# Four-layer graph attention forward pass over a batch of eight items

A Trainium2 kernel in raw Bass, and a series of changes to it. Each change is traced through the code, then its result is given.

The kernel loads the weights and turns five of them once, computes the first item's layer 0 projections before the loop, and then runs `nc.Fori(0, B)` over the items, preparing the next item's layer 0 at the end of each trip. The tensor engine runs projections, scores, turns and value products; the vector and scalar engines evacuate PSUM and, with the Pool engine, do the softmax, bias and normalisation work; SP issues the DMAs. Each q and k projection is split into two fp16 parts, which SP stacks by DMA into `q_cat` and `k_cat` so that one 128-row matmul forms the whole product. Most uses of the PSUM banks are handed out by the `Ring` objects, and many SBUF views share the bytes of `pt` at different times. The engines are ordered by counted semaphores; `clear_semaphores` resets those in the list `batch_sems`, followed by an all-engine barrier.

## The inputs

The reference program's inputs, by name, type and shape:

~~~text
x: float32 [8, 1024, 256]
adj: float32 [8, 1024, 1024]
L0_gnn_W_q: float32 [256, 256]
L0_gnn_b_q: float32 [256]
L0_gnn_W_k: float32 [256, 256]
L0_gnn_b_k: float32 [256]
L0_gnn_W_v: float32 [256, 256]
L0_gnn_b_v: float32 [256]
L0_gnn_w_g: float32 [512]
L0_gnn_b_g: float32 []
L1_gnn_fc_w: float32 [256, 256]
L1_gnn_fc_b: float32 [256]
L1_gnn_q_w: float32 [1, 256]
L1_gnn_q_b: float32 [1]
L1_gnn_k_w: float32 [1, 256]
L1_gnn_k_b: float32 [1]
L2_gnn_Wq: float32 [256, 256]
L2_gnn_bq: float32 [256]
L2_gnn_Wk: float32 [256, 256]
L2_gnn_bk: float32 [256]
L2_gnn_Wv: float32 [256, 256]
L2_gnn_bv: float32 [256]
L2_gnn_Wo: float32 [256, 256]
L2_gnn_bo: float32 [256]
L2_gnn_g1: float32 [256]
L2_gnn_b1: float32 [256]
L2_gnn_g2: float32 [256]
L2_gnn_b2: float32 [256]
L2_gnn_Wf1: float32 [256, 1024]
L2_gnn_bf1: float32 [1024]
L2_gnn_Wf2: float32 [1024, 256]
L2_gnn_bf2: float32 [256]
L3_gnn_Wq: float32 [256, 256]
L3_gnn_bq: float32 [256]
L3_gnn_Wk: float32 [256, 256]
L3_gnn_bk: float32 [256]
L3_gnn_Wv: float32 [256, 256]
L3_gnn_bv: float32 [256]
L3_gnn_Wo: float32 [256, 256]
L3_gnn_bo: float32 [256]
L3_gnn_gamma: float32 [256]
L3_gnn_beta: float32 [256]
~~~

## The kernel

This version passes the check below. Parts that the changes do not touch are left out, as marked.

~~~python
from contextlib import ExitStack
import concourse.bass as bass
from concourse import mybir
P = 128
B, N, D = 8, 1024, 256
H = 8
HD = D // H
F = 4 * D
NT = N // P
DC = D // P
FC = F // P
HG = 4
UNITS = H * NT
GROUPS = UNITS // 8
PAIRS = GROUPS // 2
HALF = 512
LAG = 3
PROBS = 4
SCALE = float(HD) ** -0.5
LN_EPS = 1e-5
LOG_EPS = 1e-9
ADJ_MIN = 1e-8
NEG_INF = -1e9
LEAK = 0.01
BIG = 3.0e38
ALU = mybir.AluOpType
ACT = mybir.ActivationFunctionType
F32 = mybir.dt.float32
F16 = mybir.dt.float16
STACK = [0, 2, 3]
LAST_STEP = 8 * (GROUPS - 1) + 22
class Ring:
    def __init__(self, banks):
        self.banks, self.index, self.owner, self.nth, self.count = banks, {}, [], [], {"act": 0, "dve": 0}
    def add(self, key, owner):
        self.index[key] = len(self.owner)
        self.owner.append(owner)
        self.count[owner] += 1
        self.nth.append(self.count[owner])
    def bank(self, key):
        return self.index[key] % self.banks
    def filled(self, key):
        return self.index[key] + 1
    def wait_free(self, eng, key, emptied):
        k = self.index[key] - self.banks
        if k >= 0:
            eng.wait_ge(emptied[self.owner[k]], self.nth[k])
def turn_ring():
    ring = Ring(3)
    def attention(a):
        for s in range(LAST_STEP + 1):
            u = s - LAG
            if 0 <= u < UNITS:
                ring.add((a, "P", u, 0), "act")
                ring.add((a, "P", u, 1), "act" if a == 1 else "dve")
            if s >= 20 and (s - 20) % 8 == 0:
                ring.add((a, "O", (s - 20) // 8), "dve")
            if a and s >= 29 and (s - 29) % 16 == 0:
                ring.add((a, "T", (s - 29) // 16), "act")
            if a and s >= 30 and (s - 30) % 16 == 0:
                ring.add((a, "W", (s - 30) // 16), "dve")
    attention(0)
    for t in range(NT):
        ring.add(("gat", t, 0), "act")
        ring.add(("gat", t, 1), "dve")
    attention(1)
    attention(2)
    return ring
def projections(ring, layer):
    for i in range(4):
        ring.add((layer, "xT", i), "act" if layer == 2 or i % 2 == 0 else "dve")
    if layer == 0:
        for i in range(2):
            ring.add((0, "c", i), "act")
    for i in range(8):
        ring.add((layer, "qk", i), "act")
    for i in range(4):
        ring.add((layer, "v", i), "dve")
def first_ring():
    ring = Ring(4)
    projections(ring, 0)
    return ring
def dense_ring():
    ring = Ring(4)
    for i in range(4):
        ring.add((1, "xT", i), "act" if i % 2 == 0 else "dve")
    for i in range(4):
        ring.add((1, "feat", i), "dve")
    for i in range(4):
        ring.add((1, "featT", i), "act")
    for i in range(2):
        ring.add((1, "k", i), "act")
    projections(ring, 2)
    for i in range(4):
        ring.add(("ffn", "xT", i), "act")
    for i in range(2 * FC):
        ring.add(("ffn", "up", i), "act")
    for i in range(4):
        ring.add(("ffn", "down", i), "dve")
    projections(ring, 3)
    projections(ring, 0)
    return ring
COLS = {}
_at = 0
for _name, _n in (("bq0", DC), ("bk0", DC), ("bq1", DC), ("bk1", DC), ("bq2", DC), ("bk2", DC), ("g1", DC),
                  ("b1", DC), ("g2", DC), ("b2", DC), ("bf1", FC), ("fcb", DC), ("kw", DC), ("wgc", DC),
                  ("bg", 1), ("qb", 1), ("kb", 1), ("sbq0", DC), ("sbq1", DC), ("sbq2", DC),
                  ("log_eps", 1), ("minus_half", NT)):
    COLS[_name] = _at
    _at += _n
NCOLS = _at
def graph_layers(nc, t):
    ctx = ExitStack()
    def sb(name, shape, dt=F32):
        return ctx.enter_context(nc.sbuf_tensor(name, shape, dt))
    def sem(name):
        return ctx.enter_context(nc.semaphore(name))
    ident = sb("ident", [P, P])
    vec = sb("vec", [P, NCOLS])
    w_qkv = [sb(f"w_qkv{a}", [P, 3, DC, D]) for a in range(3)]
    w_o = [None] + [sb(f"w_o{a}", [P, DC, D]) for a in (1, 2)]
    w_fc = sb("w_fc", [P, DC, D])
    w_up = sb("w_up", [P, DC, F])
    w_down = sb("w_down", [P, FC, D])
    rows = sb("rows", [P, 11, D])
    R_BV, R_BO, R_BF2, R_GAMMA, R_BETA, R_WGA, R_FCB, R_QW = (0, 1, 2), (None, 3, 4), 5, 6, 7, 8, 9, 10
    wide = sb("wide", [P, 2, DC, P])
    x_sb = sb("x_sb", [P, NT, D])
    ring_adj = sb("ring_adj", [P, 4, N])
    pt = sb("pt", [P, 2, 8, NT, P])
    probs = sb("probs", [P, PROBS, N])
    q_cat = sb("q_cat", [P, H, N], F16)
    k_cat = sb("k_cat", [P, H, N], F16)
    v_sb = sb("v_sb", [P, NT, D])
    col_row = sb("col_row", [P, N])
    small = sb("small", [P, 256])
    o_turned = sb("o_turned", [P, 2 * P])
    o_nat = sb("o_nat", [P, 2, D])
    o_T = sb("o_T", [P, DC, 2 * P])
    flat = pt[:, :, :, :, :].rearrange("p a b c d -> p (a b c d)")
    xT = flat[:, 0:DC * N].rearrange("p (c n) -> p c n", c=DC)
    x_next = ring_adj[:, 0:2, :].rearrange("p s (t d) -> p (s t) d", d=D)
    normed = flat[:, 2048:4096].rearrange("p (t d) -> p t d", t=NT)
    qk_f32 = flat[:, 4096:6144].rearrange("p (i n) -> p i n", i=4)
    parts = flat[:, 6144:10240].bitcast(F16).rearrange("p (w s g n) -> p w s g n", w=2, s=2, g=2)
    products = flat[:, 2048:4096].rearrange("p (t d) -> p t d", t=NT)
    featT = flat[:, 10240:12288].rearrange("p (c n) -> p c n", c=DC)
    gat_pt = flat[:, 12288:14336].rearrange("p (b m n) -> p b m n", b=2, m=NT)
    act_up = flat[:, 8192:16384].rearrange("p (f n) -> p f n", f=FC)
    sums, gated = small[:, 0:64], small[:, 64:128]
    low, low2 = small[:, 128:136], small[:, 136:144]
    recip = small[:, 144:152]
    row_add = small[:, 152:160]
    stats = small[:, 160:208].rearrange("p (t s) -> p t s", t=NT)
    mean_var = small[:, 208:224].rearrange("p (t s) -> p t s", t=NT)
    var_eps, rstd = small[:, 224:232], small[:, 232:240]
    low_units = sb("low_units", [P, PROBS])
    bank_sc = ctx.enter_context(nc.psum_tensor("bank_sc", [P, 4, HALF], F32))
    bank_tr = ctx.enter_context(nc.psum_tensor("bank_tr", [P, 3, HALF], F32))
    bank_o = ctx.enter_context(nc.psum_tensor("bank_o", [P, 2 * P], F32))
    def col(name, c=0):
        return vec[:, COLS[name] + c:COLS[name] + c + 1]
    raw = flat.rearrange("p (w c n) -> p w c n", c=DC, n=D)
    turned = [(t["L1_gnn_fc_w"], w_fc[:, :, :]), (t["L3_gnn_Wq"], w_qkv[2][:, 0]), (t["L3_gnn_Wk"], w_qkv[2][:, 1]),
              (t["L3_gnn_Wv"], w_qkv[2][:, 2]), (t["L3_gnn_Wo"], w_o[2][:, :, :])]
    w_in, id_zero, id_ready, w_turned, w_copied, consts = (sem("w_in"), sem("id_zero"), sem("id_ready"),
                                                           sem("w_turned"), sem("w_copied"), sem("consts"))
    chunks = lambda ap: ap.rearrange("(c p) n -> p c n", p=P)
    columns = [("bq0", "L0_gnn_b_q"), ("bk0", "L0_gnn_b_k"), ("bq1", "L2_gnn_bq"), ("bk1", "L2_gnn_bk"),
               ("bq2", "L3_gnn_bq"), ("bk2", "L3_gnn_bk"), ("g1", "L2_gnn_g1"), ("b1", "L2_gnn_b1"),
               ("g2", "L2_gnn_g2"), ("b2", "L2_gnn_b2"), ("bf1", "L2_gnn_bf1"), ("fcb", "L1_gnn_fc_b")]
    on_rows = [(R_BV[0], "L0_gnn_b_v"), (R_BV[1], "L2_gnn_bv"), (R_BV[2], "L3_gnn_bv"), (R_BO[1], "L2_gnn_bo"),
               (R_BO[2], "L3_gnn_bo"), (R_BF2, "L2_gnn_bf2"), (R_GAMMA, "L3_gnn_gamma"), (R_BETA, "L3_gnn_beta"),
               (R_FCB, "L1_gnn_fc_b")]
    loads = [(raw[:, i], chunks(w)) for i, (w, _) in enumerate(turned)]
    loads += [(w_qkv[0][:, i], chunks(t["L0_gnn_W_" + n])) for i, n in enumerate("qkv")]
    loads += [(w_qkv[1][:, i], chunks(t["L2_gnn_W" + n])) for i, n in enumerate("qkv")]
    loads += [(w_o[1][:, :, :], chunks(t["L2_gnn_Wo"])), (w_up[:, :, :], chunks(t["L2_gnn_Wf1"])),
              (w_down[:, :, :], chunks(t["L2_gnn_Wf2"]))]
    for name, source in columns:
        n = t[source].shape[0] // P
        loads.append((vec[:, COLS[name]:COLS[name] + n], t[source].rearrange("(c p) -> p c", p=P)))
    loads.append((vec[:, COLS["kw"]:COLS["kw"] + DC], t["L1_gnn_k_w"].rearrange("a (c p) -> p (a c)", p=P)))
    loads.append((vec[:, COLS["wgc"]:COLS["wgc"] + DC], t["L0_gnn_w_g"][D:2 * D].rearrange("(c p) -> p c", p=P)))
    loads += [(rows[:, r], t[source].partition_broadcast(P)) for r, source in on_rows]
    loads += [(rows[:, R_WGA], t["L0_gnn_w_g"][0:D].partition_broadcast(P)),
              (rows[:, R_QW], t["L1_gnn_q_w"].rearrange("a d -> (a d)").partition_broadcast(P)),
              (col("bg"), t["L0_gnn_b_g"].partition_broadcast(P)), (col("qb"), t["L1_gnn_q_b"].partition_broadcast(P)),
              (col("kb"), t["L1_gnn_k_b"].partition_broadcast(P))]
    with nc.allow_non_contiguous_dma(reason="small vectors, once"), nc.Block() as block:
        @block.sync
        def _(sp):
            for dst, src in loads:
                sp.dma_start(dst, src).then_inc(w_in, 16)
            sp.wait_ge(w_in, 16 * len(loads))
        @block.gpsimd
        def _(pool):
            pool.memset(ident[:, :], 0.0).then_inc(id_zero, 1)
            pool.wait_ge(id_zero, 1)
            pool.affine_select(out=ident[:, :], in_=ident[:, :], compare_op=ALU.not_equal, fill=1.0, base=0,
                               pattern=[[-1, P]], channel_multiplier=1).then_inc(id_ready, 1)
        @block.tensor
        def _(pe):
            pe.wait_ge(id_ready, 1)
            pe.wait_ge(w_in, 16 * len(loads))
            for i in range(len(turned)):
                if i >= 4:
                    pe.wait_ge(w_copied, i - 3)
                for ci in range(DC):
                    for co in range(DC):
                        last = pe.transpose(bank_sc[:, i % 4, (ci * DC + co) * P:(ci * DC + co + 1) * P],
                                            raw[:, i, co, ci * P:(ci + 1) * P], ident[:, :])
                last.then_inc(w_turned, 1)
        @block.vector
        def _(dve):
            dve.wait_ge(w_in, 16 * len(loads))
            for a in range(3):
                dve.tensor_scalar(vec[:, COLS[f"sbq{a}"]:COLS[f"sbq{a}"] + DC],
                                  vec[:, COLS[f"bq{a}"]:COLS[f"bq{a}"] + DC], SCALE, None, ALU.mult).then_inc(consts, 1)
            dve.memset(col("log_eps"), LOG_EPS).then_inc(consts, 1)
            dve.memset(vec[:, COLS["minus_half"]:COLS["minus_half"] + NT], -0.5).then_inc(consts, 1)
            for w, name in enumerate(("wgc", "kw")):
                for c in range(DC):
                    dve.tensor_copy(wide[:, w, c], col(name, c).to_broadcast([P, P])).then_inc(consts, 1)
            for i, (_, dst) in enumerate(turned):
                dve.wait_ge(w_turned, i + 1)
                dve.tensor_copy(dst, bank_sc[:, i % 4, :].rearrange("p (c n) -> p c n", c=DC)).then_inc(w_copied, 1)
            dve.wait_ge(w_copied, len(turned))
            dve.wait_ge(consts, 9)
    turn, dense = turn_ring(), dense_ring()
    x_in, x_res_in = sem("x_in"), sem("x_res_in")
    adj_in = [sem(f"adj_in{i}") for i in range(4)]
    cat_in = [sem(f"cat_in{g}") for g in range(2)]
    y_out = sem("y_out")
    pe_dense, pe_scores, pe_turn, pe_pv = sem("pe_dense"), sem("pe_scores"), sem("pe_turn"), sem("pe_pv")
    dense_free = {"act": sem("dense_free_act"), "dve": sem("dense_free_dve")}
    turn_free = {"act": sem("turn_free_act"), "dve": sem("turn_free_dve")}
    v_low, v_gate, v_parts, v_x, v_rowadd, v_own = (sem("v_low"), sem("v_gate"), sem("v_parts"), sem("v_x"),
                                                    sem("v_rowadd"), sem("v_own"))
    v_stats, v_normed, v_leaky = sem("v_stats"), sem("v_normed"), sem("v_leaky")
    a_exp, a_ln, a_o, a_line = sem("a_exp"), sem("a_ln"), sem("a_o"), sem("a_line")
    p_clip, p_own, p_bias, p_rstd, p_y = sem("p_clip"), sem("p_own"), sem("p_bias"), sem("p_rstd"), sem("p_y")
    batch_sems = [x_in, x_res_in, *adj_in, *cat_in, y_out, pe_dense, pe_scores, pe_turn, pe_pv, *dense_free.values(),
                  *turn_free.values(), v_low, v_gate, v_parts, v_x, v_rowadd, v_own, v_stats, v_normed, v_leaky,
                  a_exp, a_ln, a_o, a_line, p_clip, p_own, p_bias, p_rstd, p_y]
    X_DONE = [GROUPS, GROUPS + NT, GROUPS + NT + PAIRS, GROUPS + NT + 2 * PAIRS, GROUPS + NT + 3 * PAIRS]
    exps_before = [0, UNITS + NT, 2 * UNITS + NT]
    v_low_before = exps_before
    pvs_before = [0, GROUPS + NT, 2 * GROUPS + NT]
    def unit(u):
        p, g, n, j = u // 16, u // 8 % 2, u // 4 % 2, u % 4
        return p, g, n, HG * g + j, 2 * p + n
    def turned_by(a, group, owner):
        return max(turn.nth[turn.index[(a, "P", u, i)]] for u in range(8 * group, 8 * group + 8) for i in range(2)
                   if turn.owner[turn.index[(a, "P", u, i)]] == owner)
    class Stage:
        def __init__(self, ring, parts, stacks, rowadd, adj, ln, own, bias):
            self.ring, self.parts, self.stacks, self.rowadd = ring, parts, stacks, rowadd
            self.adj, self.ln, self.own, self.bias = adj, ln, own, bias
    before_loop = Stage(first_ring(), parts=0, stacks=0, rowadd=0, adj=0, ln=0, own=0, bias=0)
    in_loop = Stage(dense, parts=16, stacks=2, rowadd=1, adj=4 * NT // 4 - 1, ln=NT - 2 + NT, own=NT - 2,
                    bias=3 * NT - 2)
    def sp_load_adj(sp, item, i):
        sp.dma_start(ring_adj[:, i % 4, :], t["adj"][item, (i % NT) * P:(i % NT + 1) * P, :].rearrange(
            "o p m -> p (o m)")).then_inc(adj_in[i % 4], 16)
    def x_of(item):
        return t["x"][item].rearrange("o (t p) d -> p (o t) d", p=P)
    def sp_stack_parts(sp, parts_before):
        for g in range(2):
            for w, (cat, order) in enumerate(((q_cat, (0, 0, 1, 1)), (k_cat, (0, 1, 0, 1)))):
                sp.wait_ge(v_parts, parts_before + 4 * g + 2 * w + 2)
                for j in range(HG):
                    for r, part in enumerate(order):
                        sp.dma_start(cat[32 * r:32 * r + 32, HG * g + j, :], parts[32 * j:32 * j + 32, w, part, g, :]
                                     ).then_inc(cat_in[g], 16)
    STACK_DMAS = 32
    def sp_layer0(sp, item, st):
        sp_load_adj(sp, item, 2)
        sp_load_adj(sp, item, 3)
        sp.wait_ge(pe_dense, st.ring.filled((0, "xT", 3)))
        sp.wait_ge(v_rowadd, st.rowadd + 1)
        sp_load_adj(sp, item, 0)
        sp_load_adj(sp, item, 1)
        sp_stack_parts(sp, st.parts)
    def sp_layer0_end(sp, st):
        for i in range(4):
            sp.wait_ge(adj_in[i], 16 * (st.adj + 1))
        for g in range(2):
            sp.wait_ge(cat_in[g], 16 * STACK_DMAS * (st.stacks + 1))
        sp.wait_ge(x_res_in, 16)
    def pool_soul_bias(pool, n, ln, own):
        tile = ring_adj[:, n % 4, :]
        pool.wait_ge(a_ln, ln)
        pool.tensor_tensor(tile, tile, col_row[:, :], ALU.add).then_inc(p_own, 1)
        pool.wait_ge(p_own, own)
        pool.tensor_scalar(tile, tile, row_add[:, n:n + 1], None, ALU.add).then_inc(p_bias, 1)
    def pool_layer0(pool, st):
        pool.wait_ge(dense_free["act"], st.ring.nth[st.ring.index[(0, "c", 1)]])
        pool.wait_ge(v_rowadd, st.rowadd + 1)
        for n in range(2):
            pool_soul_bias(pool, n, st.ln + n + 1, st.own + n + 1)
    def pe_bank(pe, ring, key):
        ring.wait_free(pe, key, dense_free)
        return bank_sc[:, ring.bank(key), :]
    def pe_turn_x(pe, ring, layer, src, ready=None):
        for i in range(4):
            if ready is not None:
                ready(i // 2)
            out = pe_bank(pe, ring, (layer, "xT", i))
            for q in range(4):
                last = pe.transpose(out[:, q * P:(q + 1) * P],
                                    src[:, 4 * (i // 2) + q, (i % 2) * P:(i % 2 + 1) * P], ident[:, :])
            last.then_inc(pe_dense, 1)
    def pe_xT_there(pe, ring, layer, halves=(0, 1)):
        for h in halves:
            for i in (2 * h, 2 * h + 1):
                k = ring.index[(layer, "xT", i)]
                pe.wait_ge(dense_free[ring.owner[k]], ring.nth[k])
    def pe_product(pe, ring, key, lhs, rhs, chunks=DC):
        out = pe_bank(pe, ring, key)
        for c in range(chunks):
            last = pe.matmul(out, lhs(c), rhs(c), start=(c == 0), stop=(c == chunks - 1))
        last.then_inc(pe_dense, 1)
    def pe_rows_product(pe, ring, key, lhs, rhs, chunks=DC):
        out = pe_bank(pe, ring, key)
        for n in range(2):
            for c in range(chunks):
                last = pe.matmul(out[:, n * D:(n + 1) * D], lhs(n, c), rhs(c), start=(c == 0), stop=(c == chunks - 1))
        last.then_inc(pe_dense, 1)
    def pe_project(pe, ring, a):
        layer, w = STACK[a], w_qkv[a]
        for i in range(8):
            g, m, h = i // 4, i // 2 % 2, i % 2
            pe_product(pe, ring, (layer, "qk", i), lambda c: w[:, m, c, g * P:(g + 1) * P],
                       lambda c: xT[:, c, h * HALF:(h + 1) * HALF])
        for i in range(4):
            pe_rows_product(pe, ring, (layer, "v", i), lambda n, c: xT[:, c, (2 * i + n) * P:(2 * i + n + 1) * P],
                            lambda c: w[:, 2, c, :])
    def pe_layer0_start(pe, st):
        pe.wait_ge(x_in, 16)
        pe_turn_x(pe, st.ring, 0, x_next)
        pe_xT_there(pe, st.ring, 0)
        for i in range(2):
            pe_product(pe, st.ring, (0, "c", i), lambda c: wide[:, 0, c, :],
                       lambda c: xT[:, c, i * HALF:(i + 1) * HALF])
    def act_evacuate(act, ring, key, dst, func=ACT.Copy, **kw):
        act.wait_ge(pe_dense, ring.filled(key))
        act.activation(dst, bank_sc[:, ring.bank(key), :], func, **kw).then_inc(dense_free["act"], 1)
    def act_take_xT(act, ring, layer, gain=None, shift=None):
        for i in range(4):
            if ring.owner[ring.index[(layer, "xT", i)]] == "act":
                h, c = i // 2, i % 2
                dst = xT[:, c, h * HALF:(h + 1) * HALF]
                if gain is None:
                    act_evacuate(act, ring, (layer, "xT", i), dst)
                else:
                    act_evacuate(act, ring, (layer, "xT", i), dst, ACT.Identity, bias=col(shift, c), scale=col(gain, c))
    def act_take_qk(act, ring, a, parts_before):
        for i in range(8):
            g, m = i // 4, i // 2 % 2
            if i >= 4:
                act.wait_ge(v_parts, parts_before + i - 3)
            bias = col(f"bk{a}", g) if m else col(f"sbq{a}", g)
            act_evacuate(act, ring, (STACK[a], "qk", i), qk_f32[:, i % 4, :], ACT.Identity, bias=bias,
                         scale=1.0 if m else SCALE)
    def act_layer0_start(act, st):
        act_take_xT(act, st.ring, 0)
        for i in range(2):
            act_evacuate(act, st.ring, (0, "c", i), col_row[:, i * HALF:(i + 1) * HALF])
    def act_layer0_end(act, st):
        act_take_qk(act, st.ring, 0, st.parts)
        for n in range(2):
            act.wait_ge(adj_in[n], 16 * (st.adj + 1))
            act.activation(ring_adj[:, n, :], ring_adj[:, n, :], ACT.Ln, bias=col("log_eps")).then_inc(a_ln, 1)
    class Own:
        def __init__(self, dve):
            self.dve, self.n = dve, 0
        def mark(self, ins):
            self.n += 1
            ins.then_inc(v_own, 1)
        def wait(self):
            self.dve.wait_ge(v_own, self.n)
        def link(self, ins):
            self.mark(ins)
            self.wait()
    def dve_take_xT(dve, ring, layer):
        for i in range(4):
            if ring.owner[ring.index[(layer, "xT", i)]] == "dve":
                h, c = i // 2, i % 2
                dve.wait_ge(pe_dense, ring.filled((layer, "xT", i)))
                dve.tensor_copy(xT[:, c, h * HALF:(h + 1) * HALF], bank_sc[:, ring.bank((layer, "xT", i)), :]
                                ).then_inc(dense_free["dve"], 1)
    def dve_row_sums(dve, own, src, r, add):
        for n in range(NT):
            own.mark(dve.tensor_tensor_reduce(products[:, n, :], src[:, n, :], rows[:, r, :], 1.0, 0.0, ALU.mult,
                                              ALU.add, low[:, n:n + 1]))
        own.wait()
        dve.tensor_scalar(row_add, low, add, None, ALU.add).then_inc(v_rowadd, 1)
    def dve_split_qk(dve, own, ring, a):
        for i in range(8):
            g, m, h = i // 4, i // 2 % 2, i % 2
            dve.wait_ge(dense_free["act"], ring.nth[ring.index[(STACK[a], "qk", i)]])
            hi, lo = (parts[:, m, s, g, h * HALF:(h + 1) * HALF] for s in range(2))
            own.link(dve.tensor_copy(hi, qk_f32[:, i % 4, :]))
            dve.tensor_tensor(lo, qk_f32[:, i % 4, :], hi, ALU.subtract).then_inc(v_parts, 1)
    def dve_take_rows(dve, ring, key, i, r):
        dve.wait_ge(pe_dense, ring.filled(key))
        dve.tensor_tensor(v_sb[:, 2 * i:2 * i + 2, :],
                          bank_sc[:, ring.bank(key), :].rearrange("p (n d) -> p n d", n=2),
                          rows[:, r:r + 1, :].to_broadcast([P, 2, D]), ALU.add).then_inc(dense_free["dve"], 1)
    def dve_layer0_start(dve, own, st):
        dve_take_xT(dve, st.ring, 0)
        dve.wait_ge(x_in, 16)
        dve_row_sums(dve, own, x_next, R_WGA, col("bg"))
    def dve_layer0_end(dve, own, st):
        dve_split_qk(dve, own, st.ring, 0)
        for i in range(4):
            dve_take_rows(dve, st.ring, (0, "v", i), i, R_BV[0])
    with nc.Block() as block:
        @block.sync
        def _(sp):
            sp.dma_start(x_next, x_of(slice(0, 1))).then_inc(x_in, 16)
            sp.dma_start(x_sb[:, :, :], x_of(slice(0, 1))).then_inc(x_res_in, 16)
            sp_layer0(sp, slice(0, 1), before_loop)
            sp_layer0_end(sp, before_loop)
        @block.gpsimd
        def _(pool):
            pool_layer0(pool, before_loop)
        @block.tensor
        def _(pe):
            pe_layer0_start(pe, before_loop)
            pe_project(pe, before_loop.ring, 0)
        @block.scalar
        def _(act):
            act.preload_act_table_set("natural_log_exp_and_others")
            act_layer0_start(act, before_loop)
            act_layer0_end(act, before_loop)
        @block.vector
        def _(dve):
            own = Own(dve)
            dve_layer0_start(dve, own, before_loop)
            dve_layer0_end(dve, own, before_loop)
    def clear_semaphores():
        for s in batch_sems:
            nc.sync.sem_clear(s)
        nc.all_engine_barrier()
    clear_semaphores()
    with nc.Fori(0, B) as b:
        next_item = bass.ds((b + 1) % B, 1)
        with nc.Block() as block:
            @block.sync
            def _(sp):
# ... lines 453 to 466 left out
                sp.wait_ge(v_low, 2 * UNITS + NT + 48)
                sp.dma_start(x_next, x_of(next_item)).then_inc(x_in, 16)
                sp.wait_ge(v_low, 3 * UNITS + NT)
                sp_layer0(sp, next_item, in_loop)
                sp.wait_ge(v_normed, 3 * NT)
                sp.dma_start(x_sb[:, :, :], x_of(next_item)).then_inc(x_res_in, 16)
                sp.wait_ge(p_y, NT)
                sp.dma_start(t["out"][bass.ds(b, 1)].rearrange("o (t p) d -> p (o t) d", p=P), normed
                             ).then_inc(y_out, 16)
                sp_layer0_end(sp, in_loop)
                sp.wait_ge(y_out, 16)
            @block.gpsimd
            def _(pool):
                def clip(i):
                    tile = ring_adj[:, i % 4, :]
                    pool.wait_ge(adj_in[i % 4], 16 * (i // 4))
                    pool.tensor_scalar(tile, tile, ADJ_MIN, None, ALU.max).then_inc(p_clip, 1)
                def bias(i):
                    tile = ring_adj[:, i % 4, :]
                    if i < NT:
                        pool_soul_bias(pool, i, i - 1, i - 1)
                        return
                    pool.wait_ge(adj_in[i % 4], 16 * (i // 4))
                    if i < 2 * NT:
                        pool.tensor_scalar(tile, tile, 1.0, -NEG_INF, ALU.subtract, ALU.mult).then_inc(p_bias, 1)
                    else:
                        pool.tensor_scalar(tile, tile, 2.0, -1.0, ALU.mult, ALU.add).then_inc(p_bias, 1)
                def reciprocal_std(n):
                    pool.wait_ge(v_stats, n + 1)
                    pool.tensor_tensor(rstd, var_eps, vec[:, COLS["minus_half"]:COLS["minus_half"] + NT], ALU.pow
                                       ).then_inc(p_rstd, 1)
# ... lines 498 to 516 left out
            def _(pe):
                def scores(a, u):
                    p, g, n, h, tile = unit(u)
                    if a and u % 8 == 0 and u < 16:
                        pe.wait_ge(cat_in[g], 16 * STACK_DMAS * a)
                    if a and u == 0:
                        k = dense.index[(STACK[a], "qk", 7)]
                        pe.wait_ge(dense_free["act"], dense.nth[k])
                        pe.wait_ge(dense_free["dve"], dense.nth[dense.index[(STACK[a], "v", 3)]])
                    if u >= 2:
                        pe.wait_ge(v_low, v_low_before[a] + u - 1)
                    for h2 in range(2):
                        last = pe.matmul(bank_sc[:, 2 * (u % 2) + h2, :], q_cat[:, h, tile * P:(tile + 1) * P],
                                         k_cat[:, h, h2 * HALF:(h2 + 1) * HALF], start=True, stop=True)
                    last.then_inc(pe_scores, 1)
                def turn_probs(key, src, slot):
                    for i in range(2):
                        turn.wait_free(pe, (*key, i), turn_free)
                        for q in range(4):
                            last = pe.transpose(bank_tr[:, turn.bank((*key, i)), q * P:(q + 1) * P],
                                                src[:, (4 * i + q) * P:(4 * i + q + 1) * P], ident[:, :])
                        last.then_inc(pe_turn, 1)
                def attention(a, meanwhile=None):
                    for s in range(LAST_STEP + 1):
# ... lines 541 to 551 left out
                        if 0 <= group < GROUPS:
# ... lines 553 to 566 left out
                            if NT - 1 in tiles:
                                last.then_inc(pe_pv, 1)
                        if s == LAST_STEP - 4 and meanwhile:
                            meanwhile()
                        if s >= 20 and (s - 20) % 8 == 0:
# ... lines 572 to 575 left out
                            for n in range(2):
                                last = pe.transpose(bank_tr[:, turn.bank(key), n * P:(n + 1) * P],
                                                    o_turned[:, n * P:(n + 1) * P], ident[:, :])
                            last.then_inc(pe_turn, 1)
                        if a and s >= 29 and (s - 29) % 16 == 0:
                            pair = (s - 29) // 16
# ... lines 582 to 585 left out
                            for c in range(DC):
                                for n in range(2):
                                    last = pe.transpose(bank_tr[:, turn.bank(key), (2 * c + n) * P:(2 * c + n + 1) * P],
                                                        o_nat[:, n, c * P:(c + 1) * P], ident[:, :])
                            last.then_inc(pe_turn, 1)
                        if a and s >= 30 and (s - 30) % 16 == 0:
                            pair = (s - 30) // 16
# ... lines 593 to 595 left out
                            for n in range(2):
                                for c in range(DC):
                                    last = pe.matmul(bank_tr[:, turn.bank(key), n * D:(n + 1) * D],
                                                     o_T[:, c, n * P:(n + 1) * P], w_o[a][:, c, :],
                                                     start=(c == 0), stop=(c == DC - 1))
                            last.then_inc(pe_turn, 1)
                attention(0)
                pe.wait_ge(v_x, X_DONE[0])
# ... lines 604 to 608 left out
                for i in range(4):
                    c, h = i // 2, i % 2
                    pe_product(pe, dense, (1, "featT", i), lambda k: w_fc[:, k, c * P:(c + 1) * P],
                               lambda k: xT[:, k, h * HALF:(h + 1) * HALF])
                pe.wait_ge(dense_free["act"], dense.nth[dense.index[(1, "featT", 3)]])
                for i in range(2):
                    pe_product(pe, dense, (1, "k", i), lambda c: wide[:, 1, c, :],
                               lambda c: featT[:, c, i * HALF:(i + 1) * HALF])
                for s in range(NT + 1):
# ... lines 618 to 621 left out
                    if n >= 0:
# ... lines 623 to 625 left out
                        if n == 0:
                            pe.wait_ge(dense_free["dve"], dense.nth[dense.index[(1, "feat", 3)]])
                            pe.wait_ge(dense_free["act"], dense.nth[dense.index[(1, "k", 1)]])
                        if n >= 4:
                            pe.wait_ge(v_x, X_DONE[0] + n - 3)
                        for m in range(NT):
                            last = pe.matmul(bank_sc[:, n % 4, 0:D], gat_pt[:, n % 2, m, :], v_sb[:, m, :],
                                             start=(m == 0), stop=(m == NT - 1))
                        last.then_inc(pe_pv, 1)
                pe_turn_x(pe, dense, 2, normed, lambda h: pe.wait_ge(v_normed, 4 * (h + 1)))
                pe_xT_there(pe, dense, 2)
# ... lines 637 to 640 left out
                for i in range(2 * FC):
                    f, h = i // 2, i % 2
                    pe_product(pe, dense, ("ffn", "up", i), lambda c: w_up[:, c, f * P:(f + 1) * P],
                               lambda c: xT[:, c, h * HALF:(h + 1) * HALF])
                pe.wait_ge(dense_free["act"], dense.nth[dense.index[("ffn", "up", 2 * FC - 1)]])
                for i in range(4):
                    pe_rows_product(pe, dense, ("ffn", "down", i),
# ... lines 648 to 655 left out
            def _(act):
                def log(i):
                    tile = ring_adj[:, i % 4, :]
                    if i < NT:
                        if i >= 4:
                            act.wait_ge(adj_in[i % 4], 16 * (i // 4))
                        act.activation(tile, tile, ACT.Ln, bias=col("log_eps")).then_inc(a_ln, 1)
                    else:
                        act.wait_ge(p_clip, i - 3 * NT + 1)
                        act.activation(tile, tile, ACT.Ln).then_inc(a_ln, 1)
                def take_turned(key, dst):
                    act.wait_ge(pe_turn, turn.filled(key))
                    act.activation(dst, bank_tr[:, turn.bank(key), :], ACT.Copy).then_inc(turn_free["act"], 1)
                def attention(a, meanwhile=None):
                    first = STACK[a] * NT
                    for s in range(LAST_STEP + 1):
                        u = s - LAG
                        if 0 <= u < UNITS:
                            group = u // 8
                            if u % 8 == 0 and group >= 2:
                                act.wait_ge(pe_pv, pvs_before[a] + group - 1)
                            for i in range(2 if a == 1 else 1):
                                take_turned((a, "P", u, i), pt[:, group % 2, u % 8, 4 * i:4 * i + 4, :])
# ... lines 679 to 685 left out
                        if s >= 18 and (s - 18) % 8 == 0 and s < 8 * GROUPS + 18:
                            group = (s - 18) // 8
                            act.wait_ge(pe_pv, pvs_before[a] + group + 1)
                            if group >= 1:
                                act.wait_ge(pe_turn, turn.filled((a, "O", group - 1)))
                            act.activation(o_turned[:, :], bank_o[:, :], ACT.Copy).then_inc(a_o, 1)
                        if s == LAST_STEP - 4 and meanwhile:
                            meanwhile()
                        if a and s >= 29 and (s - 29) % 16 == 0:
                            pair = (s - 29) // 16
                            if pair >= 1:
                                act.wait_ge(pe_turn, turn.filled((a, "W", pair - 1)))
                            take_turned((a, "T", pair), o_T[:, :, :].rearrange("p c n -> p (c n)"))
                act.preload_act_table_set("natural_log_exp_and_others")
# ... lines 700 to 708 left out
                act.wait_ge(v_rowadd, 1)
                act.wait_ge(dense_free["act"], dense.nth[dense.index[(1, "k", 1)]])
                for s in range(NT + 2):
                    if s < NT:
                        if s >= PROBS:
                            act.wait_ge(pe_turn, turn.filled(("gat", s - PROBS, 1)))
                        act.activation(probs[:, s % PROBS, :], col_row[:, :], ACT.Identity,
                                       bias=row_add[:, s:s + 1]).then_inc(a_line, 1)
# ... lines 717 to 722 left out
                    if n >= 0:
                        if n >= 2:
                            act.wait_ge(pe_pv, GROUPS + n - 1)
                        take_turned(("gat", n, 0), gat_pt[:, n % 2, 0:4, :])
                act_take_xT(act, dense, 2, "g1", "b1")
# ... lines 728 to 742 left out
            def _(dve):
                own = Own(dve)
                link = own.link
                def biased(a, u):
                    p, g, n, h, tile = unit(u)
                    dve.wait_ge(pe_scores, a * UNITS + u + 1)
                    if g == 0 and u % 16 in (0, 4):
                        i = STACK[a] * NT + tile
# ... lines 751 to 754 left out
                    if u >= PROBS:
                        dve.wait_ge(pe_turn, turn.filled((a, "P", u - PROBS, 1)))
                    dve.tensor_tensor_reduce(probs[:, u % PROBS, :], bank_sc[:, 2 * (u % 2):2 * (u % 2) + 2, :],
                                             ring_adj[:, tile % 4, :], -1.0, BIG, ALU.add, ALU.min,
                                             low_units[:, u % PROBS:u % PROBS + 1]).then_inc(v_low, 1)
                def gate(u):
                    p, g, n, h, tile = unit(u)
                    dve.wait_ge(a_exp, exps_before[1] + u + 1)
                    dve.scalar_tensor_tensor(out=probs[:, u % PROBS, :], in0=ring_adj[:, tile % 4, :],
                                             scalar=5.0 / 3.0, in1=probs[:, u % PROBS, :], op0=ALU.add,
                                             op1=ALU.mult, accum_out=gated[:, u:u + 1]).then_inc(v_gate, 1)
                def finish(a, group):
# ... lines 767 to 778 left out
                    key = (a, "O", group)
                    dve.wait_ge(pe_turn, turn.filled(key))
                    ins = dve.tensor_tensor(
                        o_nat[:, :, g * P:(g + 1) * P].rearrange("p n (j d) -> p n j d", j=HG),
# ... lines 783 to 789 left out
                def project_out(a, pair):
                    key = (a, "W", pair)
                    xs = x_sb[:, 2 * pair:2 * pair + 2, :]
                    if pair:
                        row_stats(range(2 * pair - 2, 2 * pair))
                    link(dve.tensor_tensor(xs, xs, rows[:, R_BO[a]:R_BO[a] + 1, :].to_broadcast([P, 2, D]), ALU.add))
                    dve.wait_ge(pe_turn, turn.filled(key))
                    dve.tensor_tensor(xs, xs, bank_tr[:, turn.bank(key), :].rearrange("p (n d) -> p n d", n=2),
                                      ALU.add).then_inc(turn_free["dve"], 1)
                    dve.wait_ge(turn_free["dve"], turn.nth[turn.index[key]])
                    dve.sem_inc(v_x, 1)
                def take_turned(key, dst):
                    dve.wait_ge(pe_turn, turn.filled(key))
                    dve.tensor_copy(dst, bank_tr[:, turn.bank(key), :].rearrange("p (m n) -> p m n", n=P)
                                    ).then_inc(turn_free["dve"], 1)
# ... lines 805 to 822 left out
                def row_stats(tiles):
                    for i in tiles:
                        own.mark(dve.bn_stats(stats[:, i, :], x_sb[:, i, :]))
                    own.wait()
                    for i in tiles:
                        own.mark(dve.bn_aggr(mean_var[:, i, :], stats[:, i, :]))
                def norm(n, rest):
                    row_stats(rest)
                    own.wait()
                    dve.tensor_scalar(var_eps, mean_var[:, :, 1], LN_EPS, None, ALU.add).then_inc(v_stats, 1)
                    dve.wait_ge(p_rstd, n + 1)
                    for i in range(NT):
                        dve.tensor_scalar(normed[:, i, :], x_sb[:, i, :], mean_var[:, i, 0:1], rstd[:, i:i + 1],
                                          ALU.subtract, ALU.mult).then_inc(v_normed, 1)
                    dve.wait_ge(v_normed, (n + 1) * NT)
# ... lines 838 to 895 left out
INPUTS = ["x", "adj", "L0_gnn_W_q", "L0_gnn_b_q", "L0_gnn_W_k", "L0_gnn_b_k", "L0_gnn_W_v", "L0_gnn_b_v",
# ... lines 897 to 901 left out
def kernel(**inputs):
# ... lines 903 to 907 left out
    for name in INPUTS:
# ... lines 909 to 912 left out
        tensors[name] = nc.dram_tensor(f"in_{name}", a.shape, mybir.dt.from_np(a.dtype), kind="ExternalInput").ap()
    tensors["out"] = nc.dram_tensor("out_0", (B, N, D), F32, kind="ExternalOutput").ap()
# ... lines 915 to 917 left out
~~~

## The check

Each version is built for the chip and then run in the instruction-level simulator with its race detector on. The run must end, and the outputs must be finite and agree with the reference within bounds. A version can fail by a data race (a PSUM bank conflict among them), a semaphore race, a deadlock, NaN or inf, wrong values, a read of memory that it has not written, or a refusal by the build. The simulator fills memory that was never written with NaN and refuses most reads of bytes that still belong to an earlier tile.

## Change 1, to the kernel above

~~~diff
--- before.py
+++ after.py
@@ -137,6 +137,7 @@
     o_turned = sb("o_turned", [P, 2 * P])
     o_nat = sb("o_nat", [P, 2, D])
     o_T = sb("o_T", [P, DC, 2 * P])
+    spill = nc.dram_tensor("spill", (2, 2, 2, P, N), F16, kind="Internal").ap()
     flat = pt[:, :, :, :, :].rearrange("p a b c d -> p (a b c d)")
     xT = flat[:, 0:DC * N].rearrange("p (c n) -> p c n", c=DC)
     x_next = ring_adj[:, 0:2, :].rearrange("p s (t d) -> p (s t) d", d=D)
@@ -228,6 +229,7 @@
             dve.wait_ge(w_copied, len(turned))
             dve.wait_ge(consts, 9)
     turn, dense = turn_ring(), dense_ring()
+    parts_out = [sem("q_parts_out"), sem("k_parts_out")]
     x_in, x_res_in = sem("x_in"), sem("x_res_in")
     adj_in = [sem(f"adj_in{i}") for i in range(4)]
     cat_in = [sem(f"cat_in{g}") for g in range(2)]
@@ -240,7 +242,7 @@
     v_stats, v_normed, v_leaky = sem("v_stats"), sem("v_normed"), sem("v_leaky")
     a_exp, a_ln, a_o, a_line = sem("a_exp"), sem("a_ln"), sem("a_o"), sem("a_line")
     p_clip, p_own, p_bias, p_rstd, p_y = sem("p_clip"), sem("p_own"), sem("p_bias"), sem("p_rstd"), sem("p_y")
-    batch_sems = [x_in, x_res_in, *adj_in, *cat_in, y_out, pe_dense, pe_scores, pe_turn, pe_pv, *dense_free.values(),
+    batch_sems = [*parts_out, x_in, x_res_in, *adj_in, *cat_in, y_out, pe_dense, pe_scores, pe_turn, pe_pv, *dense_free.values(),
                   *turn_free.values(), v_low, v_gate, v_parts, v_x, v_rowadd, v_own, v_stats, v_normed, v_leaky,
                   a_exp, a_ln, a_o, a_line, p_clip, p_own, p_bias, p_rstd, p_y]
     X_DONE = [GROUPS, GROUPS + NT, GROUPS + NT + PAIRS, GROUPS + NT + 2 * PAIRS, GROUPS + NT + 3 * PAIRS]
@@ -267,13 +269,15 @@
         return t["x"][item].rearrange("o (t p) d -> p (o t) d", p=P)
     def sp_stack_parts(sp, parts_before):
         for g in range(2):
+            for w in range(2):
+                sp.wait_ge(v_parts, parts_before + 4 * g + 2 * w + 2)
+                sp.dma_start(spill[w, g].rearrange("s p n -> p s n"), parts[:, w, :, g, :]).then_inc(parts_out[w], 16)
             for w, (cat, order) in enumerate(((q_cat, (0, 0, 1, 1)), (k_cat, (0, 1, 0, 1)))):
-                sp.wait_ge(v_parts, parts_before + 4 * g + 2 * w + 2)
-                for j in range(HG):
-                    for r, part in enumerate(order):
-                        sp.dma_start(cat[32 * r:32 * r + 32, HG * g + j, :], parts[32 * j:32 * j + 32, w, part, g, :]
-                                     ).then_inc(cat_in[g], 16)
-    STACK_DMAS = 32
+                sp.wait_ge(parts_out[w], 16 * (parts_before // 4 + g + 1))
+                for r, part in enumerate(order):
+                    sp.dma_start(cat[32 * r:32 * r + 32, HG * g:HG * g + HG, :],
+                                 spill[w, g, part].rearrange("(j d) n -> d j n", j=HG)).then_inc(cat_in[g], 16)
+    STACK_DMAS = 8
     def sp_layer0(sp, item, st):
         sp_load_adj(sp, item, 2)
         sp_load_adj(sp, item, 3)
~~~

The DMAs that filled `q_cat` and `k_cat` straight from `parts` are replaced by writes of `parts` to a DRAM tensor `spill` and eight wider reads per group, ordered by two new semaphores in `parts_out`. Two things are to be checked: whether each wait on `parts_out[w]` holds until that group's `spill` write has landed, and whether every earlier read of a `spill` slice finishes before that slice is rewritten.

For one `g`, SP issues the `q` write and the `k` write, each adding 16 to its own `parts_out[w]`, and waits on both before the next `g` begins. Each semaphore therefore has at most one write in flight. `dve_split_qk` adds 8 to `v_parts` per stack against two writes per `w`, so `parts_before // 4` counts the earlier writes: with `parts=16` there are four, and the `g` = 0 threshold is 16 × 5 = 80, this write included. `parts_out` and `v_parts` are cleared from the same list. The DMA page of the Trainium skill makes the full 16 mean landed data, so each wait holds.

The reads of a group add 8 × 16 = 128 to `cat_in[g]`, which equals `16 * STACK_DMAS`. `sp_layer0_end` waits for them before a trip's first stack. Layer 3's parts are projected from layer 2's output, hence after attention 1's scores, which waited for `cat_in[g]`. The next item's layer 0 stands behind `sp.wait_ge(v_low, 3 * UNITS + NT)`, hence after attention 2's scores. Every slice has been read before its rewrite.

Verdict: it passes the check.

Result: the version passed the check.

## Change 2, on top of change 1

~~~diff
--- before.py
+++ after.py
@@ -242,7 +242,7 @@
     v_stats, v_normed, v_leaky = sem("v_stats"), sem("v_normed"), sem("v_leaky")
     a_exp, a_ln, a_o, a_line = sem("a_exp"), sem("a_ln"), sem("a_o"), sem("a_line")
     p_clip, p_own, p_bias, p_rstd, p_y = sem("p_clip"), sem("p_own"), sem("p_bias"), sem("p_rstd"), sem("p_y")
-    batch_sems = [*parts_out, x_in, x_res_in, *adj_in, *cat_in, y_out, pe_dense, pe_scores, pe_turn, pe_pv, *dense_free.values(),
+    batch_sems = [x_in, x_res_in, *adj_in, *cat_in, y_out, pe_dense, pe_scores, pe_turn, pe_pv, *dense_free.values(),
                   *turn_free.values(), v_low, v_gate, v_parts, v_x, v_rowadd, v_own, v_stats, v_normed, v_leaky,
                   a_exp, a_ln, a_o, a_line, p_clip, p_own, p_bias, p_rstd, p_y]
     X_DONE = [GROUPS, GROUPS + NT, GROUPS + NT + PAIRS, GROUPS + NT + 2 * PAIRS, GROUPS + NT + 3 * PAIRS]
~~~

The two `parts_out` semaphores are taken out of `batch_sems`, while `sp_stack_parts` goes on incrementing them and waiting on them. Two things are to be checked: whether each `parts_out[w]` threshold computed from `parts_before` is reached only once the matching `spill` write has landed, on every pass, and whether `cat_in[g]` at its full count means that `q_cat` and `k_cat` hold the current item's parts.

Before the loop, `sp_layer0(sp, slice(0, 1), before_loop)` stacks with `parts_before` = 0. Each `parts_out[w]` receives 16 for `g` = 0 and 16 for `g` = 1, against thresholds of 16 and 32, and ends at 32. `clear_semaphores` then resets what `batch_sems` lists: `v_parts` returns to 0, while both `parts_out` stay at 32. `in_loop` has `parts=16` and `stacks=2`, so two stacks precede the next item's layer 0 within a trip, the first counting `v_parts` from 0. There SP issues the write of `spill[0, 0]`, which will bring `parts_out[0]` to 48, and waits for 16 × (0 + 0 + 1) = 16. The old 32 satisfies that at once, and the reads of `spill[w, g, part]` go out with the write in flight. The DMA page of the Trainium skill says that a shared queue does not order two such DMAs.

`cat_in[g]` still receives 8 × 16 = 128, but that count reports that the reads landed in `q_cat` and `k_cat`. Their source may be the earlier stack's bytes, so `scores` may multiply stale parts.

Verdict: it fails with a data race.

Result: the version failed with a data race.

~~~text
RaceCondition: Single-core race (core 0)
READ(spill) without proper synchronization with prior op WRITE(spill) that updates q_parts_out to 48, but this READ only waited on q_parts_out >= 32. Both are SDMA packets (numbered per (queue, engine) ring, over the whole run, in the order their producers registered them): prior is packets on HWDGE queue of SP (qSPDynamicHW) engines 0,1,2,3,4,5,6,7,8,9,10,11,12,13,14,15 (#84 on engine 0); current is packets on HWDGE queue of SP (qSPDynamicHW) engines 0,1,2,3,4,5,6,7,8,9,10,11,12,13,14,15 (#86 on engine 0): the two DMAs spray these bytes over their engines differently (or the simulator does no [cut]
[cut]
~~~

## Change 3, on top of change 1

~~~diff
--- before.py
+++ after.py
@@ -229,7 +229,7 @@
             dve.wait_ge(w_copied, len(turned))
             dve.wait_ge(consts, 9)
     turn, dense = turn_ring(), dense_ring()
-    parts_out = [sem("q_parts_out"), sem("k_parts_out")]
+    parts_out = sem("parts_out")
     x_in, x_res_in = sem("x_in"), sem("x_res_in")
     adj_in = [sem(f"adj_in{i}") for i in range(4)]
     cat_in = [sem(f"cat_in{g}") for g in range(2)]
@@ -242,7 +242,7 @@
     v_stats, v_normed, v_leaky = sem("v_stats"), sem("v_normed"), sem("v_leaky")
     a_exp, a_ln, a_o, a_line = sem("a_exp"), sem("a_ln"), sem("a_o"), sem("a_line")
     p_clip, p_own, p_bias, p_rstd, p_y = sem("p_clip"), sem("p_own"), sem("p_bias"), sem("p_rstd"), sem("p_y")
-    batch_sems = [*parts_out, x_in, x_res_in, *adj_in, *cat_in, y_out, pe_dense, pe_scores, pe_turn, pe_pv, *dense_free.values(),
+    batch_sems = [parts_out, x_in, x_res_in, *adj_in, *cat_in, y_out, pe_dense, pe_scores, pe_turn, pe_pv, *dense_free.values(),
                   *turn_free.values(), v_low, v_gate, v_parts, v_x, v_rowadd, v_own, v_stats, v_normed, v_leaky,
                   a_exp, a_ln, a_o, a_line, p_clip, p_own, p_bias, p_rstd, p_y]
     X_DONE = [GROUPS, GROUPS + NT, GROUPS + NT + PAIRS, GROUPS + NT + 2 * PAIRS, GROUPS + NT + 3 * PAIRS]
@@ -271,9 +271,9 @@
         for g in range(2):
             for w in range(2):
                 sp.wait_ge(v_parts, parts_before + 4 * g + 2 * w + 2)
-                sp.dma_start(spill[w, g].rearrange("s p n -> p s n"), parts[:, w, :, g, :]).then_inc(parts_out[w], 16)
+                sp.dma_start(spill[w, g].rearrange("s p n -> p s n"), parts[:, w, :, g, :]).then_inc(parts_out, 16)
             for w, (cat, order) in enumerate(((q_cat, (0, 0, 1, 1)), (k_cat, (0, 1, 0, 1)))):
-                sp.wait_ge(parts_out[w], 16 * (parts_before // 4 + g + 1))
+                sp.wait_ge(parts_out, 16 * (parts_before // 2 + 2 * g + w + 1))
                 for r, part in enumerate(order):
                     sp.dma_start(cat[32 * r:32 * r + 32, HG * g:HG * g + HG, :],
                                  spill[w, g, part].rearrange("(j d) n -> d j n", j=HG)).then_inc(cat_in[g], 16)
~~~

The two semaphores of `parts_out` are merged into one, and the waits in `sp_stack_parts` now count the `q` and `k` writes to `spill` together. Two things are to be checked: whether each `parts_out` threshold can be reached only after the particular `spill` write it stands for has fully landed, and whether `parts_before // 2 + 2 * g + w + 1` matches the number of writes issued by then.

In `sp_stack_parts` the inner `for w in range(2)` issues both writes of a `g` before any wait on `parts_out`: the `q` write to `spill[0, g]`, then the `k` write to `spill[1, g]`, each adding 16 to the one semaphore. With `parts_before` = 0 and `g` = 0, SP then waits for 16 × (0 + 0 + 0 + 1) = 16 while increments up to 32 are outstanding. Each write spans 128 partitions and so runs on 16 DMA engines, each posting +1 when its own share has landed. Eight engines that have finished both writes supply 16 while the other eight have finished neither. The DMA page of the Trainium skill describes this case of two DMAs in flight on one semaphore. The wait can pass with half of the `q` write missing, and the reads into `q_cat` can then take bytes of `spill` that this write has not yet filled.

As a count, `parts_before // 2` is right: 8 `v_parts` per stack stand for four writes. But at the `w` = 0 wait `2 * g + 2` writes of this stack have been issued, against a threshold for `2 * g + 1`. Only the `w` = 1 wait equals the issued total.

Verdict: it fails with a semaphore race.

Result: the version failed with a semaphore race.

~~~text
SemaphoreRace: SP (I-182) waits for semaphore $106 parts_out >= 16, which can be met by SP (I-178) (incremented it to 16) and also by SP (I-180) (incremented it to 32): on hardware the wait may pass after either.
~~~
